# A change to a kernel

A Trainium2 kernel in raw Bass. Each change is traced through the code before it is run; then its result is given, and at the end why.

## The kernel

This version passes the check below. Parts that the changes do not touch are left out, as marked.

~~~python
from contextlib import ExitStack
import concourse.bass as bass
from concourse import mybir
F32 = mybir.dt.float32
F32R = mybir.dt.float32r
BF16 = mybir.dt.bfloat16
I32 = mybir.dt.int32
ALU = mybir.AluOpType
ACT = mybir.ActivationFunctionType
AX = mybir.AxisListType
P = 128
BANK = 512
PADS = P
LN_EPS = 1e-5
LOWEST = -3.0e38
def wait(eng, sem, n):
    if not isinstance(n, int) or n > 0:
        eng.wait_ge(sem, n)
def xattn_moe(nc, x, ctx, Wq, Wk, Wv, Wo, bo, gate_w, gate_b, w1, b1, w3, b3, w2, b2,
              sw1, sb1, sw3, sb3, sw2, sb2, out):
    B, N, D = x.shape
    _, NK, DC = ctx.shape
    INNER = Wq.shape[1]
    DH = 64
    HEADS = INNER // DH
    E, _, H = w1.shape
    TOP = 2
    T = B * N
    NT = T // P
    TPB = N // P
    KD = D // P
    HK = HEADS * NK
    NJ = INNER // P
    BK = B * NK
    KC = [(0, P), (P, DC - P)]
    SCALE = DH ** -0.5
# ... lines 37 to 53 stand in the diff
    def tiles_of(rows):
        return rows[0:T, :].rearrange("(b p j) d -> p b j d", p=P, j=TPB)
    x_tiles = tiles_of(x.rearrange("b n d -> (b n) d"))
    out_tiles = tiles_of(out)
    xn2_dram = nc.dram_tensor("xn2_scratch", [T + PADS, D], F32, kind="Internal").ap()
    acc_dram = [nc.dram_tensor(f"acc{i}_scratch", [T + PADS, D], F32, kind="Internal").ap() for i in range(2)]
    slots_dram = nc.dram_tensor("slots_scratch", [BLOCKS * P, 2], I32, kind="Internal").ap()
    xn2_tiles = tiles_of(xn2_dram)
    acc_tiles = [tiles_of(a) for a in acc_dram]
    stack = ExitStack()
    with stack:
        def sb(name, shape, dt, on=stack):
            return on.enter_context(nc.sbuf_tensor(name, shape, dt))
        def sem(name):
            return stack.enter_context(nc.semaphore(name))
# ... lines 69 to 79 left out
        pre = ExitStack()
# ... lines 81 to 89 left out
        yrow = sb("yrow", [P, YRING, D], F32)
        ws13h = sb("ws13h", [P, KD, 2 * H], F32R)
        ws2h = sb("ws2h", [P, KH, D], F32R)
        raw = ExitStack()
# ... lines 94 to 96 left out
        ws13l = sb("ws13l", [P, KD, 2 * H], F32R)
        ws2l = sb("ws2l", [P, KH, D], F32R)
        bs13 = sb("bs13", [P, 2 * H], F32)
        init = ExitStack()
# ... lines 101 to 111 stand in the diff
        wkl = sb("wkl", [P, 2, INNER], F32R, pre)
# ... lines 113 to 124 stand in the diff
        xTl = sb("xTl", [P, 2, D], F32R, att)
        st1 = sb("st1", [P, 2, 6], F32, att)
        mv1 = sb("mv1", [P, 2, 2], F32, att)
        rs1 = sb("rs1", [P, 2, 2], F32, att)
        nm1 = sb("nm1", [P, 2, 1], F32, att)
        pre = ExitStack()
        raw = ExitStack()
# ... lines 132 to 156 left out
        marked = sb("marked", [P, TOP, 8, E], F32, att)
        mark = sb("mark", [P, TOP, 8, E], F32, att)
        score = sb("score", [P, 8, E], F32, att)
        biased = sb("biased", [P, 8, E], F32, att)
        chosen = sb("chosen", [P, 8 + 1, E], BF16, att)
# ... lines 162 to 167 stand in the diff
        math = ExitStack()
        sb("below_math", [P, (E - 2) * KD * 2 * H], F32, math)
        rest_marked = sb("rest_marked", [P, TOP, NREST, E], F32, math)
        rest_mark = sb("rest_mark", [P, TOP, NREST, E], F32, math)
# ... lines 172 to 177 left out
        passed8 = sb("passed8", [P, NU, E], F32, math)
        begin8 = sb("begin8", [P, NU, E], F32, math)
        units = sb("units", [P, 4, NU], F32, math)
        sums8 = sb("sums8", [P, 3, E], F32, math)
# ... lines 182 to 196 stand in the diff
        hid = sb("hid", [P, 2, H3], F32)
        hTh = sb("hTh", [P, H3], F32R)
        hTl = sb("hTl", [P, H3], F32R)
        uv = sb("uv", [P, 2, H], F32)
        logits = sb("logits", [P, NT, E], F32)
        tri = sb("tri", [P, P], BF16)
# ... lines 203 to 209 left out
        ps = stack.enter_context(nc.psum_tensor("ps", [P, 8, BANK], F32))
        def f32(ap):
            return ap.bitcast(F32)
# ... lines 213 to 236 left out
        pad2_zero = sem("pad2_zero")
        const_ok = sem("const_ok")
        table_out = sem("table_out")
        zero_out = sem("zero_out")
# ... lines 241 to 255 left out
        xTl_ok = sem("xTl_ok")
# ... lines 257 to 267 left out
        O_ok = sem("O_ok")
# ... lines 269 to 276 left out
        xn2_out = sems("xn2_out")
# ... lines 278 to 280 left out
        lg_ok = sem("lg_ok")
        rt = sem("rt")
        rt_sub = sem("rt_sub")
        rt_exp = sem("rt_exp")
        chosen_ok = sem("chosen_ok")
        rank_ok = sem("rank_ok")
        slot_ok = sem("slot_ok")
        eid_ok = sem("eid_ok")
        rank_copied = sem("rank_copied")
        empty_raw = sem("empty_raw")
# ... lines 291 to 298 stand in the diff
        gather_in = [sem(f"gather_in{i}") for i in range(RING)]
        X_ok = sem("X_ok")
# ... lines 301 to 305 left out
        h_ok = sem("h_ok")
        H_ok = sem("H_ok")
# ... lines 308 to 317 stand in the diff
        out_ok = sem("out_ok")
        all_out = sem("all_out")
        y_out = sems("y_out")
        NALL = NT + NU
        def steps(n, lead, lag, body, begun=None):
            for s in range(-lead if begun is None else begun, n + lag):
                body(s, s % 2)
# ... lines 325 to 330 left out
        LAG = 4
        def unit_steps(eng, body, begun=0):
            r0 = (R0 + LAG + RING) // RING * RING
            r1 = r0 + (R1 - r0) // RING * RING
            for s in range(begun, r0):
                body(s, s % RING)
            loop(eng, r0, r1, lambda s, m: body(s, m, True), RING)
            for s in range(r1, NALL + LAG):
# ... lines 339 to 346 stand in the diff
            return len([i for i in range(NALL) if not R0 <= i < R1 and i < t and i % RING == t % RING])
        def has(t, n):
            return not isinstance(t, int) or 0 <= t < n
# ... lines 350 to 370 left out
        def _(sp):
            def tile_step(s, par):
                t = s + 3
                if has(t, NT):
                    wait(sp, xn_ok, t - 1)
                    sp.dma_start(xin[:, (par + 1) % 2, :], x_tiles[:, t // TPB, t % TPB, :]).then_inc(x_in[(par + 1) % 2], 16)
                t = s - 5
                if has(t, NT):
                    wait(sp, xn2_ok, t + 1)
                    sp.dma_start(xn2_tiles[:, t // TPB, t % TPB, :], xn2[:, (par + 1) % 2, :]).then_inc(xn2_out[(par + 1) % 2], 16)
                t = s - 4
                if has(t, NT):
                    wait(sp, x2_ok, t + 1)
                    sp.dma_start(acc_tiles[0][:, t // TPB, t % TPB, :], x2[:, par, :]).then_inc(x2_out[par], 16)
                t = s - 2
                if has(t, NT):
                    wait(sp, x2_ok, t - 1)
                    sp.dma_start(xres[:, par, :], x_tiles[:, t // TPB, t % TPB, :]).then_inc(xres_in[par], 16)
# ... lines 389 to 402 left out
            sp.dma_start(bs13[:, 0:H], sb1.rearrange("(a d) -> a d", a=1).to_broadcast([P, H])).then_inc(small_in, 16)
            sp.dma_start(bs13[:, H:2 * H], sb3.rearrange("(a d) -> a d", a=1).to_broadcast([P, H])).then_inc(small_in, 16)
            sp.dma_start(ws13[:, :, 0:H], sw1.rearrange("(k p) h -> p k h", p=P)).then_inc(sw_in, 16)
            sp.dma_start(ws13[:, :, H:2 * H], sw3.rearrange("(k p) h -> p k h", p=P)).then_inc(sw_in, 16)
            sp.wait_ge(raw2_zero, 1)
            sp.dma_start(ws2[:, 0:KH - 1, :], sw2[0:(KH - 1) * P, :].rearrange("(c p) d -> p c d", p=P)).then_inc(sw_in, 16)
            sp.dma_start(ws2[0:HR, KH - 1, :], sw2[(KH - 1) * P:H, :]).then_inc(sw_in, 16)
            sp.dma_start(ws2[HR:HR + 1, KH - 1, :], sb2.rearrange("(a d) -> a d", a=1)).then_inc(sw_in, 16)
# ... lines 411 to 447 stand in the diff
                                 b[e, :].rearrange("(a h) -> a h", a=1).to_broadcast([P, H])).then_inc(b13_in, 16)
            def unit_slots(u):
# ... lines 450 to 472 stand in the diff
            sp.wait_ge(Y_ok, R1)
# ... lines 474 to 480 stand in the diff
                    sp.dma_start(sums[:, i, q, :, :], acc_tiles[i][:, b, j:j + QUAD, :]).then_inc(sums_in[q], 16)
            for q in range(NT // QUAD):
                b, j = divmod(q * QUAD, TPB)
                sp.wait_ge(out_ok, q + 1)
                sp.dma_start(out_tiles[:, b, j:j + QUAD, :], sums[:, 0, q, :, :]).then_inc(all_out, 16)
            sp.wait_ge(all_out, 16 * (NT // QUAD))
        @block.gpsimd
        def _(pool):
# ... lines 489 to 492 left out
            pool.memset(ws2[:, KH - 1, :], 0.0).then_inc(raw2_zero, 1)
# ... lines 494 to 496 left out
            pool.iota(record[:, :, :, 0].rearrange("p (b j) k -> p b j k", j=TPB), pattern=[[N, B], [1, TPB], [0, TOP]], base=0,
                      channel_multiplier=TPB).then_inc(const_ok, 1)
# ... lines 499 to 503 left out
            def tile_step(s, par):
                t = s + 1
                if has(t, NT):
                    p = (par + 1) % 2
                    wait(pool, mv1_ok, t + 1)
                    wait(pool, xn_ok, t - 1)
                    pool.tensor_tensor(rs1[:, p, 0:1], mv1[:, p, 1:2], eps[:, :], ALU.add).then_inc(eps1_ok, 1)
                    wait(pool, eps1_ok, t + 1)
                    pool.tensor_tensor(rs1[:, p, 1:2], rs1[:, p, 0:1], minus_half[:, :], ALU.pow).then_inc(rstd1_ok, 1)
                    wait(pool, rstd1_ok, t + 1)
                    pool.tensor_scalar(nm1[:, p, :], mv1[:, p, 0:1], rs1[:, p, 1:2], -1.0, ALU.mult,
                                       ALU.mult).then_inc(nm1_ok, 1)
                t = s - 5
                if has(t, NT):
                    p = (par + 1) % 2
                    wait(pool, mv2_ok, t + 1)
                    wait(pool, xn2_ok, t - 1)
                    pool.tensor_tensor(rs2[:, p, 0:1], mv2[:, p, 1:2], eps[:, :], ALU.add).then_inc(eps2_ok, 1)
                    wait(pool, eps2_ok, t + 1)
                    pool.tensor_tensor(rs2[:, p, 1:2], rs2[:, p, 0:1], minus_half[:, :], ALU.pow).then_inc(rstd2_ok, 1)
                    wait(pool, rstd2_ok, t + 1)
                    pool.tensor_scalar(nm2[:, p, :], mv2[:, p, 0:1], rs2[:, p, 1:2], -1.0, ALU.mult,
                                       ALU.mult).then_inc(nm2_ok, 1)
                t = s - 2
                if has(t, NT):
                    p = par
                    wait(pool, inv_ok, t + 1)
                    heads = prob[:, p, :].rearrange("p (h k) -> p h k", k=NK)
                    pool.tensor_tensor(heads, heads, hinv[:, p, :].unsqueeze(2).to_broadcast([P, HEADS, NK]),
                                       ALU.mult).then_inc(norm_ok, 1)
# ... lines 534 to 537 left out
            for c, (kind, j) in enumerate(w_plan):
                if (kind, j) == ("V", 1):
                    pool.wait_ge(bo_hi, 1)
                    pool.tensor_tensor(bol[0:1, :], bo_row[0:1, :], f32(boh[0:1, :]), ALU.subtract).then_inc(bo_lo, 1)
# ... lines 542 to 549 left out
            pool.memset(yrow[:, :, :], 0.0).then_inc(zero_ok, 1)
            pool.memset(ones[:, :], 1.0).then_inc(const_ok, 1)
            pool.memset(tri[:, :], 1.0).then_inc(const_ok, 1)
# ... lines 553 to 555 left out
            pool.iota(unit_no[:, :], pattern=[[1, NU]], base=0, channel_multiplier=0, allow_small_or_imprecise_dtypes=True).then_inc(const_ok, 1)
            pool.iota(carry[:, :], pattern=[[T, E]], base=0, channel_multiplier=0, allow_small_or_imprecise_dtypes=True).then_inc(const_ok, 1)
            pool.iota(region[:, :], pattern=[[T, E]], base=0, channel_multiplier=0, allow_small_or_imprecise_dtypes=True).then_inc(const_ok, 1)
            pool.memset(chosen[:, 8, :], 0.0).then_inc(const_ok, 1)
            pool.wait_ge(const_ok, 14)
            pool.affine_select(out=tri[:, :], in_=tri[:, :], compare_op=ALU.is_gt, fill=0.0, base=0,
# ... lines 562 to 579 stand in the diff
                if s == 4:
                    pool.tensor_tensor(ws13l[:, 1, :], ws13[:, 1, :], f32(ws13h[:, 1, :]), ALU.subtract).then_inc(sw_lo, 1)
                if s == 5:
                    pool.wait_ge(sw_hi, 2)
                    pool.tensor_tensor(ws2l[:, :, :], ws2[:, :, :], f32(ws2h[:, :, :]), ALU.subtract).then_inc(sw_lo, 1)
            pool.wait_ge(table_out, 16)
            steps(NT, 1, 5, begin_step, begun=1)
            for half in xn2_out + x2_out:
# ... lines 588 to 594 stand in the diff
            pool.wait_ge(slot_ok, len(GROUPS) + 1)
            for t in range(*REST):
                for k in range(TOP):
                    scatter_record(t, k)
            def gather(u):
                m = (R0 + u) % RING
                pool.wait_ge(slots_in[u % RING], 16 * (u // RING) + 16)
                pool.wait_ge(X_ok, R0 + u - RING + 1)
                pool.indirect_dma_start(xrow[:, m, :], None, xn2_dram,
                                        bass.IndirectOffsetOnAxis(ap=slots[:, u, 0:1], axis=0)).then_inc(gather_in[m], 16)
            def scatter_add(u):
# ... lines 606 to 608 left out
                pool.indirect_dma_start(acc_dram[u % 2], bass.IndirectOffsetOnAxis(ap=slots[:, u, 0:1], axis=0),
                                        yrow[:, m % YRING, :], None, compute_op=ALU.add).then_inc(y_out[u % 2], 16)
            ahead = RING - 2
# ... lines 612 to 618 stand in the diff
                    gather(u + ahead)
        @block.scalar
        def _(act):
            def tile_step(s, par):
                t = s - 6
                if has(t, NT):
# ... lines 625 to 627 left out
                    act.activation(xn2T[:, p, :], ps[:, 0, 0:D], ACT.Copy).then_inc(xn2T_ok, 1)
                t = s - 5
                if has(t, NT):
# ... lines 631 to 633 left out
                    wait(act, xn2_out[p], before(t))
# ... lines 635 to 672 left out
            def high(kind, j):
                if j < NJ:
                    for sem_in, n in {"K": ((wk_in, 32),), "V": ((wv_in, 32),), "O": ((wo_in, 16),)}[kind]:
                        act.wait_ge(sem_in, n)
                    for out_, in_ in zip(w_pieces(kind, j, "high"), w_pieces(kind, j, "raw")):
                        last = act.activation(out_, in_, ACT.Copy)
                    last.then_inc(pre_w_hi, 1)
            for c, (kind, j, i) in enumerate(plan):
                bank = ps[:, c % 8, :]
# ... lines 682 to 705 left out
                elif kind == "V":
                    if j == 0:
# ... lines 708 to 710 left out
                        act.activation(boh[0:1, :], bo_row[0:1, :], ACT.Copy).then_inc(bo_hi, 1)
# ... lines 712 to 719 left out
                else:
                    leave(c, Uh[:, 2 * i:2 * i + 2, j, :], bank.rearrange("p (b d) -> p b d", b=2)).then_inc(pre_act, 1)
# ... lines 722 to 724 left out
            def zero_rows(rows):
                act.dma_start(rows, yrow[:, 0:rows.shape[1], :]).then_inc(zero_out, 16)
            def begin_step(s, par):
# ... lines 728 to 757 stand in the diff
                    if is_routed(t, routed):
# ... lines 759 to 770 stand in the diff
                if has(t, NALL):
                    p = m % 2
                    wait(act, X_ok, t + 1)
                    wait(act, UV_ok, t - 1)
                    act.activation(uxTh[:, p, :], ps[:, 0, 0:D], ACT.Copy).then_inc(uxTh_ok, 1)
                t = s - 3
                if has(t, NALL):
                    wait(act, H_ok, t + 1)
                    wait(act, Y_ok, t)
                    act.activation(hTh[:, :], ps[:, 5, 0:H3], ACT.Copy).then_inc(hTh_ok, 1)
                t = s - 2
                if has(t, NALL):
# ... lines 783 to 792 stand in the diff
            def heads(ap):
                return ap.rearrange("p (h k) -> p h k", k=NK)
            linked = [0]
            def link(ins):
                linked[0] += 1
                ins.then_inc(rt, 1)
                dve.wait_ge(rt, linked[0])
            def route(stage, g, a, b, marked, mark, score, biased, chosen, v, rank):
                n = b - a
                def over_e(ap):
                    return ap.unsqueeze(2).to_broadcast([P, n, E])
                def over_t(ap):
                    return ap.unsqueeze(1).to_broadcast([P, n, E])
                def best(k):
                    link(dve.tensor_reduce(v[:, 3, :], biased, AX.X, ALU.max))
                    link(dve.tensor_tensor(marked[:, 0, :, :], biased, over_e(v[:, 3, :]), ALU.is_ge))
                    link(dve.tensor_tensor(marked[:, 0, :, :], marked[:, 0, :, :], over_t(pref[:, :]), ALU.mult))
                    link(dve.tensor_reduce(v[:, 3, :], marked[:, 0, :, :], AX.X, ALU.max))
                    link(dve.tensor_tensor(mark[:, k, :, :], marked[:, 0, :, :], over_e(v[:, 3, :]), ALU.is_equal))
                if stage == 0:
                    link(dve.tensor_reduce(v[:, 0, :], logits[:, a:b, :], AX.X, ALU.max))
                    dve.tensor_tensor(marked[:, 0, :, :], logits[:, a:b, :], over_e(v[:, 0, :]), ALU.subtract).then_inc(rt_sub, 1)
                elif stage == 1:
                    dve.wait_ge(rt_exp, g + 1)
                    link(dve.tensor_reduce(v[:, 1, :], score, AX.X, ALU.add))
                    link(dve.reciprocal(v[:, 2, :], v[:, 1, :]))
                    link(dve.tensor_tensor(score, score, over_e(v[:, 2, :]), ALU.mult))
                    link(dve.tensor_tensor(biased, score, over_t(gateb_bc[:, :]), ALU.add))
                elif stage == 2:
                    best(0)
                elif stage == 3:
                    link(dve.scalar_tensor_tensor(out=biased, in0=mark[:, 0, :, :], scalar=LOWEST, in1=biased,
                                                  op0=ALU.mult, op1=ALU.add))
                    best(1)
                elif stage == 4:
                    dve.tensor_tensor(chosen[:, 0:n, :], mark[:, 0, :, :], mark[:, 1, :, :], ALU.add).then_inc(chosen_ok, 1)
                    link(dve.tensor_tensor(marked, mark, score.unsqueeze(1).to_broadcast([P, TOP, n, E]), ALU.mult))
                    link(dve.tensor_reduce(record[:, a:b, :, 1].rearrange("p t k -> p k t").bitcast(F32), marked, AX.X, ALU.add))
                else:
                    link(dve.tensor_tensor(biased, rank[:, 0:n, :], over_t(carry[:, :]), ALU.add))
                    link(dve.tensor_tensor(carry[:, :], rank[:, n, :], carry[:, :], ALU.add))
                    link(dve.tensor_tensor(marked, mark, biased.unsqueeze(1).to_broadcast([P, TOP, n, E]), ALU.mult))
                    link(dve.tensor_reduce(v[:, 4:6, :], marked, AX.X, ALU.add))
                    dve.tensor_copy(slot[:, :, a:b], v[:, 4:6, :]).then_inc(slot_ok, 1)
            def tile_step(s, par):
# ... lines 838 to 858 left out
                if has(t, NT):
# ... lines 860 to 867 left out
                    dve.tensor_tensor(heads(prob[:, p, 0:HS * NK]), scores[:, 0:HS, :],
                                      hmax[:, p, 0:HS].unsqueeze(2).to_broadcast([P, HS, NK]),
                                      ALU.subtract).then_inc(sub_ok, 1)
                t = s
                if has(t, NT):
# ... lines 873 to 875 left out
                    dve.tensor_tensor(xTl[:, p, :], ps[:, 0, 0:D], f32(xTh[:, p, :]), ALU.subtract).then_inc(xTl_ok, 1)
                t = s - 3
                if has(t, NT):
                    p = (par + 1) % 2
                    for h in range(2):
                        cols = slice(h * BANK, (h + 1) * BANK)
                        wait(dve, pTh_ok, 2 * t + h + 1)
                        dve.tensor_tensor(pTl[:, p, cols], ps[:, 3 + h, :], f32(pTh[:, p, cols]),
                                          ALU.subtract).then_inc(pTl_ok, 1)
# ... lines 885 to 891 stand in the diff
                    wait(dve, O_ok, t + 1)
                    wait(dve, xres_in[p], before(t) + 16)
                    wait(dve, x2_out[p], before(t))
                    wait(dve, xn2_ok, t - 1)
                    dve.tensor_tensor(x2[:, p, :], ps[:, 5, 0:D], xres[:, p, :], ALU.add).then_inc(x2_ok, 1)
# ... lines 897 to 902 left out
            dve.tensor_scalar(empty[:, :, 0], empty[:, :, 0], P - 1, T, ALU.bitwise_and, ALU.bitwise_or).then_inc(empty_ok, 1)
# ... lines 904 to 912 left out
            for c, (kind, j, i) in enumerate(plan):
                bank = ps[:, c % 8, :]
# ... lines 915 to 941 left out
            def begin_step(s, par):
                tile_step(s, par)
                for g, (a, b) in enumerate(GROUPS):
                    stage = s - (b + 6)
                    if stage == 0 and g == 0:
                        dve.wait_ge(const_ok, 16)
# ... lines 948 to 964 stand in the diff
                    wait(dve, uxTh_ok, t + 1)
                    wait(dve, UV_ok, t - 1)
                    dve.tensor_tensor(uxTl[:, p, :], ps[:, 0, 0:D], f32(uxTh[:, p, :]), ALU.subtract).then_inc(uxTl_ok, 1)
                t = s - 3
                if has(t, NALL):
                    wait(dve, hTh_ok, t + 1)
                    wait(dve, Y_ok, t)
                    dve.tensor_tensor(hTl[:, :], ps[:, 5, 0:H3], f32(hTh[:, :]), ALU.subtract).then_inc(hTl_ok, 1)
                t = s - 1
                if has(t, NALL):
# ... lines 975 to 983 left out
                    wait(dve, z_ok, t)
                    dve.tensor_tensor(uv[:, :, :], ps[:, 1 + 2 * p:3 + 2 * p, 0:H], bias, ALU.add).then_inc(bias_ok, 1)
# ... lines 986 to 993 stand in the diff
                    dve.wait_ge(sums_in[q], 32)
                    if q < NA // QUAD:
                        dve.tensor_tensor(both[0], both[0], both[1], ALU.add).then_inc(out_ok, 1)
                    else:
                        z0 = (q - NA // QUAD) * QUAD
                        dve.tensor_tensor(both[0], both[0], both[1], ALU.add).then_inc(sums_ok, 1)
                        dve.wait_ge(sums_ok, q - NA // QUAD + 1)
# ... lines 1001 to 1013 stand in the diff
            def rest(stage):
                route(stage, len(GROUPS), REST[0], REST[1], rest_marked[:, :, :, :], rest_mark[:, :, :, :], rest_score[:, :, :],
                      rest_biased[:, :, :], rest_chosen[:, :, :], rest_v[:, :, :],
                      ps[:, 7, 0:(NREST + 1) * E].rearrange("p (t e) -> p t e", e=E))
# ... lines 1018 to 1020 left out
            dve.wait_ge(rank_ok, len(GROUPS) + 1)
# ... lines 1022 to 1025 left out
            passed, begun, local, block_no = (units[:, i, :] for i in range(4))
# ... lines 1027 to 1048 left out
        def _(pe):
# ... lines 1050 to 1058 left out
            for c, (kind, j, i) in enumerate(plan):
                cols = slice(j * P, (j + 1) * P)
                bank = ps[:, c % 8, :]
# ... lines 1062 to 1082 left out
                else:
                    pe.wait_ge(pre_w_lo, w_number["O", j] + 1)
                    pe.wait_ge(pre_dve, number["V", j, 0] + 1)
                    for b in range(2):
# ... lines 1087 to 1089 left out
                        if j == 0:
                            pe.wait_ge(bo_lo, 1)
                            pe.matmul(bank[:, b * D:(b + 1) * D], head0[0:1, :], boh[0:1, :], start=False, stop=False)
                            last = pe.matmul(bank[:, b * D:(b + 1) * D], head0[0:1, :], bol[0:1, :], start=False, stop=True)
                last.then_inc(pre_pe, 1)
            pe.wait_ge(pre_act, NPRE)
# ... lines 1096 to 1102 stand in the diff
                                     chosen[:, t:t + 1, :].to_broadcast([P, n - t, E]), start=False, stop=(t == n - 1),
                                     skip_group_check=True)
                return last
            def tile_step(s, par):
# ... lines 1107 to 1113 left out
                if has(t, NT):
                    wait(pe, xTl_ok, t + 1)
# ... lines 1116 to 1126 left out
                if has(t, NT):
                    scores(t, (par + 1) % 2, 1).then_inc(S_ok, 1)
                t = s
                if has(t, NT):
                    p = par
                    wait(pe, xn_ok, t + 1)
                    wait(pe, xTl_ok, t)
                    wait(pe, lg_ok, t - 5)
# ... lines 1135 to 1138 left out
                if has(t, NT):
                    p = (par + 1) % 2
                    wait(pe, norm_ok, t + 1)
                    for h in range(2):
                        wait(pe, pTl_ok, 2 * t + h - 1)
                        for i in range(NJ // 2):
                            j = h * (NJ // 2) + i
                            last = pe.transpose(ps[:, 3 + h, i * P:(i + 1) * P], prob[:, p, j * P:(j + 1) * P], ident[:, :])
                        last.then_inc(PT_ok, 1)
# ... lines 1148 to 1154 stand in the diff
                    p = par
                    b = t // TPB
                    wait(pe, pTl_ok, 2 * t + 2)
                    wait(pe, x2_ok, t)
                    product(ps[:, 5, 0:D],
                            lambda k, part: (pTh, pTl)[part][:, p, k * P:(k + 1) * P],
                            lambda k, part: (Uh, Ul)[part][:, bass.ds(b, 1), k, :].rearrange("p a d -> p (a d)"),
                            NJ).then_inc(O_ok, 1)
                t = s - 5
                if has(t, NT):
                    p = (par + 1) % 2
                    wait(pe, xn2_ok, t + 1)
                    wait(pe, lg_ok, t)
                    wait(pe, xTl_ok, s + 1 if has(s, NT) else NT)
                    for g, (a, b) in enumerate(GROUPS):
                        if s == b + 6 + STAGES - 1:
                            pe.wait_ge(rank_copied, g + 1)
# ... lines 1172 to 1175 left out
            def unit_step(s, m, routed=None):
# ... lines 1177 to 1179 left out
                    return parts[part][:, bass.ds(e, 1), k, cols].rearrange("p a n -> p (a n)")
                e_uv = e_y = None
# ... lines 1182 to 1188 stand in the diff
                    if e_uv is None:
                        both = pe.value_load(step_experts[0:1, bass.ds(s - R0, 1)], min_val=0, max_val=E * E - 1)
                    e_y = both // E
                t = s - 4
                if has(t, NALL):
                    p = m % 2
                    wait(pe, hTl_ok, t + 1)
# ... lines 1196 to 1202 stand in the diff
                    product(ps[:, 6 + p, 0:D],
                            lambda k, part: (hTh, hTl)[part][:, k * P:(k + 1) * P],
                            lambda k, part: weights(w2s, e_y, k, part, slice(0, D)), KH).then_inc(Y_ok, 1)
                t = s
                if has(t, NALL):
                    if is_routed(t, routed):
                        wait(pe, gather_in[m], 16 * ((t - R0) // RING) + 16)
# ... lines 1210 to 1260 left out
~~~

## The check

Each version is built for the chip and then run in the instruction-level simulator with its race detector on. The run must end, and the outputs must be finite and agree with the reference within bounds. A version can fail by a data race, a semaphore race, a deadlock, NaN or inf, wrong values, a read of memory that it has not written, or a refusal by the build. The simulator fills memory that was never written with NaN and refuses most reads of bytes that still belong to an earlier tile.

## Change 1, to the kernel above

~~~diff
--- before.py
+++ after.py
@@ -37,17 +37,18 @@
     HS = 8
     H3 = 3 * P
     KH = H3 // P
+    EARLY13, EARLY2 = 5, 6
     HR = H - (KH - 1) * P
     NU = TOP * NT + E - 1
     RING = 8
     YRING = 4
     QUAD = 4
-    NA = 20
+    NA = 16
     NB = NT - NA
     R0, R1 = NA, NA + NU
-    GROUPS = ((0, 8), (8, 16))
-    REST = (16, NT)
-    NREST = NT - 16
+    GROUPS = ((0, 8), (8, 16), (16, 22))
+    REST = (22, NT)
+    NREST = NT - 22
     STAGES = 6
     BLOCKS = E * NT + E
     assert HK == 2 * BANK and BK == 2 * P and D == 2 * P and NK == 64 and HR < P
@@ -101,11 +102,11 @@
         empty = sb("empty", [P, BLOCKS, 2], I32, init)
         init.close()
         att = ExitStack()
-        Ah = sb("Ah", [P, B, KD, HK], F32R, att)
-        Al = sb("Al", [P, B, KD, HK], F32R, att)
         pre = ExitStack()
+        sb("A_of_batch0", [P, 2 * KD * HK], F32, pre)
         wq_sb = sb("wq_sb", [P, KD, INNER], F32, pre)
         wkh = sb("wkh", [P, 2, INNER], F32R, pre)
+        sb("A_of_batch1", [P, 2 * KD * HK], F32, pre)
         raw = ExitStack()
         wk_raw = sb("wk_raw", [P, 2, INNER], F32, raw)
         raw.close()
@@ -113,12 +114,14 @@
         wqTh = sb("wqTh", [P, 2, D], F32R, pre)
         wqTl = sb("wqTl", [P, 2, D], F32R, pre)
         kTh = sb("kTh", [P, 2, 2, BK], F32R, pre)
+        sb("A_of_batch2", [P, 2 * KD * HK], F32, pre)
         kTl = sb("kTl", [P, 2, 2, BK], F32R, pre)
         ctx_sb = sb("ctx_sb", [P, 2, DC], F32, pre)
         zeros = sb("zeros", [P, 2 * 2 * BK], F32, pre)
         pre.close()
-        Uh = sb("Uh", [P, B, NJ, D], F32R, att)
-        Ul = sb("Ul", [P, B, NJ, D], F32R, att)
+        AU = sb("AU", [P, B, 4, KD * HK], F32R, att)
+        Ah, Al = (AU[:, :, i, :].rearrange("p b (k n) -> p b k n", k=KD) for i in (0, 1))
+        Uh, Ul = (AU[:, :, i, :].rearrange("p b (j d) -> p b j d", j=NJ) for i in (2, 3))
         xin = sb("xin", [P, 2, D], F32, att)
         xn = sb("xn", [P, 2, D], F32, att)
         xTh = sb("xTh", [P, 2, D], F32R, att)
@@ -162,6 +165,15 @@
         rank = sb("rank", [P, 8 + 1, E], F32, att)
         gv = sb("gv", [P, 6, 8], F32, att)
         att.close()
+        raw = ExitStack()
+        w13_raw = sb("w13_raw", [P, E, KD, 2 * H], F32, raw)
+        w2_raw = sb("w2_raw", [P, E, KH, D], F32, raw)
+        raw.close()
+        tail = ExitStack()
+        zrow = sb("zrow", [P, NB, D], F32, tail)
+        tail.close()
+        w13l = sb("w13l", [P, E, KD, 2 * H], F32R)
+        w2l = sb("w2l", [P, E, KH, D], F32R)
         tail = ExitStack()
         sums = sb("sums", [P, 2, NT // QUAD, QUAD, D], F32, tail)
         tail.close()
@@ -182,15 +194,6 @@
         math.close()
         w13h = sb("w13h", [P, E, KD, 2 * H], F32R)
         w2h = sb("w2h", [P, E, KH, D], F32R)
-        raw = ExitStack()
-        w2_raw = sb("w2_raw", [P, E, KH, D], F32, raw)
-        w13_raw = sb("w13_raw", [P, E, KD, 2 * H], F32, raw)
-        raw.close()
-        w2l = sb("w2l", [P, E, KH, D], F32R)
-        tail = ExitStack()
-        zrow = sb("zrow", [P, NB, D], F32, tail)
-        tail.close()
-        w13l = sb("w13l", [P, E, KD, 2 * H], F32R)
         b13 = sb("b13", [P, E, 2 * H], F32)
         uxTh = sb("uxTh", [P, 2, D], F32R)
         uxTl = sb("uxTl", [P, 2, D], F32R)
@@ -291,8 +294,10 @@
         empty_ok = sem("empty_ok")
         scat_out = [sem(f"scat_out{k}") for k in range(TOP)]
         slots_in = [sem(f"slots_in{i}") for i in range(RING)]
-        raw_in = [sem(f"raw_in{e}") for e in range(E)]
-        w_hi = sem("w_hi")
+        raw13_in = [sem(f"raw13_in{e}") for e in range(E)]
+        raw2_in = [sem(f"raw2_in{e}") for e in range(E)]
+        w13_hi = sem("w13_hi")
+        w2_hi = sem("w2_hi")
         w_lo = sem("w_lo")
         b13_in = sem("b13_in")
         xrow_in = [sem(f"xrow_in{i}") for i in range(RING)]
@@ -308,10 +313,9 @@
         hTh_ok = sem("hTh_ok")
         hTl_ok = sem("hTl_ok")
         Y_ok = sem("Y_ok")
-        x2_in = [sem(f"x2_in{i}") for i in range(YRING)]
-        sum_row_ok = sem("sum_row_ok")
+        shared_row_ok = sem("shared_row_ok")
         y_ok = sem("y_ok")
-        sum_row_out = [sem(f"sum_row_out{i}") for i in range(YRING)]
+        shared_row_out = [sem(f"shared_row_out{i}") for i in range(YRING)]
         z_row_ok = sem("z_row_ok")
         sums_in = [sem(f"sums_in{q}") for q in range(NT // QUAD)]
         sums_ok = sem("sums_ok")
@@ -339,8 +343,6 @@
                 body(s, s % RING)
         def is_routed(t, routed):
             return R0 <= t < R1 if isinstance(t, int) else routed
-        def is_shared(t, routed):
-            return has(t, NALL) and not is_routed(t, routed)
         def shared_tile(t):
             return t if t < R0 else t - NU
         def loads_before(t):
@@ -411,37 +413,40 @@
             tile_step(-1, 1)
             sp.wait_ge(pre_pe, NPRE)
             sp.wait_ge(pre_dve, NPRE)
-            steps(NT, 3, 5, tile_step, begun=0)
+            def load_w13(e):
+                sp.wait_ge(O_ok, TPB if e < EARLY13 else 2 * TPB)
+                sp.dma_start(w13_raw[:, e, :, 0:H], w1[e, :, :].rearrange("(k p) h -> p k h", p=P)).then_inc(raw13_in[e], 16)
+                sp.dma_start(w13_raw[:, e, :, H:2 * H], w3[e, :, :].rearrange("(k p) h -> p k h", p=P)).then_inc(raw13_in[e], 16)
+            def load_w2(e):
+                sp.wait_ge(pad2_zero, 1 if e < EARLY2 else 2)
+                sp.dma_start(w2_raw[:, e, 0:KH - 1, :], w2[e, 0:(KH - 1) * P, :].rearrange("(c p) d -> p c d", p=P)).then_inc(raw2_in[e], 16)
+                sp.dma_start(w2_raw[0:HR, e, KH - 1, :], w2[e, (KH - 1) * P:H, :]).then_inc(raw2_in[e], 16)
+                sp.dma_start(w2_raw[HR:HR + 1, e, KH - 1, :], b2[e, :].rearrange("(a d) -> a d", a=1)).then_inc(raw2_in[e], 16)
+            def begin_step(s, par):
+                tile_step(s, par)
+                if s in (13, 14, 15, 16, 17):
+                    load_w13(s - 13)
+                if s in (21, 22, 23):
+                    load_w13(s - 16)
+                if 24 <= s < 24 + EARLY2:
+                    load_w2(s - 24)
+                if s in (31, 32):
+                    load_w2(s - 25)
+                if s == 20:
+                    for half in xn2_out:
+                        sp.wait_ge(half, 16 * RING // 2)
+                    for t in range(RING):
+                        shared_x(t)
             def shared_x(t):
                 m, i = t % RING, shared_tile(t)
                 wait(sp, X_ok, t - RING + 1)
                 sp.dma_start(xrow[:, m, :], xn2_tiles[:, i // TPB, i % TPB, :]).then_inc(xrow_in[m], 16)
-            def shared_x2(t):
-                m = t % YRING
-                wait(sp, sum_row_out[m], 16 * (t // YRING))
-                sp.dma_start(yrow[:, m, :], acc_tiles[0][:, t // TPB, t % TPB, :]).then_inc(x2_in[m], 16)
-            def shared_sum(t):
-                m = t % YRING
-                sp.wait_ge(sum_row_ok, t + 1)
-                sp.dma_start(acc_tiles[0][:, t // TPB, t % TPB, :], yrow[:, m, :]).then_inc(sum_row_out[m], 16)
+            steps(NT, 3, 5, begin_step, begun=0)
             for half in xn2_out + x2_out:
                 sp.wait_ge(half, before(NT))
-            sp.wait_ge(zero_out, 176)
-            for t in range(RING):
-                shared_x(t)
-                if t < YRING:
-                    shared_x2(t)
             sp.wait_ge(O_ok, NT)
             sp.wait_ge(lg_ok, NT)
             sp.wait_ge(x2_ok, NT)
-            for e in range(E):
-                sp.dma_start(w13_raw[:, e, :, 0:H], w1[e, :, :].rearrange("(k p) h -> p k h", p=P)).then_inc(raw_in[e], 16)
-                sp.dma_start(w13_raw[:, e, :, H:2 * H], w3[e, :, :].rearrange("(k p) h -> p k h", p=P)).then_inc(raw_in[e], 16)
-                sp.dma_start(w2_raw[:, e, 0:KH - 1, :], w2[e, 0:(KH - 1) * P, :].rearrange("(c p) d -> p c d", p=P)).then_inc(raw_in[e], 16)
-                if e == 0:
-                    sp.wait_ge(pad2_zero, 1)
-                sp.dma_start(w2_raw[0:HR, e, KH - 1, :], w2[e, (KH - 1) * P:H, :]).then_inc(raw_in[e], 16)
-                sp.dma_start(w2_raw[HR:HR + 1, e, KH - 1, :], b2[e, :].rearrange("(a d) -> a d", a=1)).then_inc(raw_in[e], 16)
             for e in range(E):
                 for i, b in enumerate((b1, b3)):
                     sp.dma_start(b13[:, e, i * H:(i + 1) * H],
@@ -450,23 +455,12 @@
                 wait(sp, slots_in[u % RING], 16 * (u // RING))
                 row = sp.value_load(unit_row[0:1, u:u + 1], min_val=0, max_val=(BLOCKS - 1) * P)
                 sp.dma_start(slots[:, u, :], slots_dram[bass.ds(row, P), :]).then_inc(slots_in[u % RING], 16)
-            for s in range(4, NA + LAG + 1):
-                if s == NA - 4:
-                    sp.wait_ge(eid_ok, 1)
-                    for half in scat_out:
-                        sp.wait_ge(half, 16 * NT)
-                    for u in range(RING):
-                        unit_slots(u)
-                t = s + 4
-                if RING <= t < NA:
-                    shared_x(t)
-                t = s - 5
-                if 0 <= t < NA:
-                    shared_sum(t)
-                t = s - 2
-                if YRING <= t < NA:
-                    shared_x2(t)
-            for u in range(RING, NU):
+            for t in range(RING, NA):
+                shared_x(t)
+            sp.wait_ge(eid_ok, 1)
+            for half in scat_out:
+                sp.wait_ge(half, 16 * NT)
+            for u in range(NU):
                 unit_slots(u)
             for t in range(R1, NALL):
                 shared_x(t)
@@ -474,7 +468,7 @@
             sp.wait_ge(y_out[0], 16 * len(range(0, NU, 2)))
             sp.wait_ge(y_out[1], 16 * len(range(1, NU, 2)))
             for m in range(YRING):
-                sp.wait_ge(sum_row_out[m], 16 * len(range(m, NA, YRING)))
+                sp.wait_ge(shared_row_out[m], 16 * len(range(m, NA, YRING)))
             for q in range(NT // QUAD):
                 b, j = divmod(q * QUAD, TPB)
                 for i in range(2):
@@ -562,18 +556,28 @@
                                pattern=[[1, P]], channel_multiplier=-1).then_inc(const_ok, 1)
             pool.affine_select(out=upto[:, :, :], in_=upto[:, :, :], compare_op=ALU.is_ge, fill=0.0, base=0,
                                pattern=[[1, E], [-1, E]], channel_multiplier=0).then_inc(const_ok, 1)
+            def scattered_by(step):
+                done = 0
+                for s in range(step + 1):
+                    routed = max([b for _, b in GROUPS if b + 6 + STAGES <= s], default=0)
+                    done = min(routed, done + (1 if s < NT else 2))
+                return done
             def scatter_record(t, k):
                 wait(pool, scat_out[k], 16 * t)
                 pool.indirect_dma_start(slots_dram, bass.IndirectOffsetOnAxis(ap=slot[:, k, t:t + 1], axis=0),
                                         record[:, t, k, :], None).then_inc(scat_out[k], 16)
             def begin_step(s, par):
                 tile_step(s, par)
-                for g, (a, b) in enumerate(GROUPS):
-                    t = a + s - (b + 6 + STAGES)
-                    if a <= t < b:
-                        pool.wait_ge(slot_ok, g + 1)
-                        for k in range(TOP):
-                            scatter_record(t, k)
+                for t in range(scattered_by(s - 1), scattered_by(s)):
+                    pool.wait_ge(slot_ok, 1 + [t < b for a, b in GROUPS].index(True))
+                    for k in range(TOP):
+                        scatter_record(t, k)
+                if s == 22:
+                    pool.wait_ge(O_ok, 2 * TPB)
+                    pool.memset(w2_raw[:, 0:EARLY2, KH - 1, :], 0.0).then_inc(pad2_zero, 1)
+                if s == 30:
+                    pool.wait_ge(O_ok, 3 * TPB)
+                    pool.memset(w2_raw[:, EARLY2:E, KH - 1, :], 0.0).then_inc(pad2_zero, 1)
                 if s == 3:
                     pool.wait_ge(sw_hi, 1)
                     pool.tensor_tensor(ws13l[:, 0, :], ws13[:, 0, :], f32(ws13h[:, 0, :]), ALU.subtract)
@@ -588,7 +592,6 @@
                 pool.wait_ge(half, before(NT))
             pool.wait_ge(O_ok, NT)
             pool.wait_ge(lg_ok, NT)
-            pool.memset(w2_raw[:, :, KH - 1, :], 0.0).then_inc(pad2_zero, 1)
             pool.memset(hid[:, :, H:H3], 0.0).then_inc(hid_one, 1)
             pool.wait_ge(hid_one, 1)
             pool.memset(hid[:, :, H:H + 1], 1.0).then_inc(hid_one, 1)
@@ -612,7 +615,7 @@
             for u in range(ahead):
                 gather(u)
             for m in range(YRING):
-                pool.wait_ge(sum_row_out[m], 16 * len(range(m, NA, YRING)))
+                pool.wait_ge(shared_row_out[m], 16 * len(range(m, NA, YRING)))
             for u in range(NU):
                 scatter_add(u)
                 if u + ahead < NU:
@@ -728,30 +731,43 @@
                 for g, (a, b) in enumerate(GROUPS):
                     if s == b + 6 + 1:
                         act.wait_ge(rt_sub, g + 1)
-                        act.activation(score[:, :, :], marked[:, 0, :, :], ACT.Exp).then_inc(rt_exp, 1)
+                        act.activation(score[:, 0:b - a, :], marked[:, 0, 0:b - a, :], ACT.Exp).then_inc(rt_exp, 1)
                 tile_step(s, par)
+                if 31 <= s < 31 + EARLY13:
+                    high13(s - 31)
                 if s == 1:
                     act.wait_ge(sw_in, 80)
                     act.activation(ws13h[:, :, :], ws13[:, :, :], ACT.Copy).then_inc(sw_hi, 1)
                 if s == 2:
                     act.activation(ws2h[:, :, :], ws2[:, :, :], ACT.Copy).then_inc(sw_hi, 1)
-                if s < 9:
-                    zero_rows(acc_dram[1].rearrange("(p n) d -> p n d", p=P)[:, 4 * s:min(4 * s + 4, NT + 1), :])
-                if s in (9, 10):
-                    zero_rows((acc_dram[0], xn2_dram)[s - 9][T:T + PADS, :].unsqueeze(1))
+                if s < NB // QUAD:
+                    b, j = divmod(NA + s * QUAD, TPB)
+                    zero_rows(acc_tiles[1][:, b, j:j + QUAD, :])
+                if 8 <= s < 11:
+                    zero_rows((acc_dram[0], xn2_dram, acc_dram[1])[s - 8][T:T + PADS, :].unsqueeze(1))
+            def high13(e):
+                act.wait_ge(raw13_in[e], 32)
+                if e < EARLY13:
+                    act.wait_ge(O_ok, 3 * TPB)
+                if e == E - 2:
+                    act.wait_ge(eid_ok, 1)
+                for k in range(KD):
+                    act.activation(w13h[:, e, k, :], w13_raw[:, e, k, :], ACT.Copy).then_inc(w13_hi, 1)
+            def high2(e):
+                act.wait_ge(raw2_in[e], 48)
+                flat = [a[:, e, :, :].rearrange("p c d -> p (c d)") for a in (w2h, w2_raw)]
+                act.activation(flat[0], flat[1], ACT.Copy).then_inc(w2_hi, 1)
             act.wait_ge(zero_ok, 1)
             steps(NT, 1, 6, begin_step, begun=0)
             act.wait_ge(rt_sub, len(GROUPS) + 1)
             act.activation(rest_score[:, :, :], rest_marked[:, 0, :, :], ACT.Exp).then_inc(rt_exp, 1)
-            def high(e):
-                act.wait_ge(raw_in[e], 80)
-                if e == E - 2:
-                    act.wait_ge(eid_ok, 1)
-                for k in range(KD):
-                    act.activation(w13h[:, e, k, :], w13_raw[:, e, k, :], ACT.Copy).then_inc(w_hi, 1)
-                flat = [a[:, e, :, :].rearrange("p c d -> p (c d)") for a in (w2h, w2_raw)]
-                act.activation(flat[0], flat[1], ACT.Copy).then_inc(w_hi, 1)
+            def shared_z(t):
+                act.wait_ge(shared_row_ok, t + 1)
+                act.dma_start(acc_tiles[1][:, t // TPB, t % TPB, :], yrow[:, t % YRING, :]).then_inc(shared_row_out[t % YRING], 16)
             def unit_step(s, m, routed=None):
+                t = s - 5
+                if isinstance(t, int) and 0 <= t < NA:
+                    shared_z(t)
                 t = s - 4
                 if has(t, NALL):
                     y = m % YRING
@@ -759,12 +775,16 @@
                         u = t - R0
                         wait(act, Y_ok, t + 1)
                         if isinstance(u, int) and u < YRING:
-                            act.wait_ge(sum_row_out[y], 16 * len(range(y, NA, YRING)))
+                            act.wait_ge(shared_row_out[y], 16 * len(range(y, NA, YRING)))
                         else:
                             wait(act, y_out[m % 2], 16 * ((s - R0 - 6) // 2))
                         act.activation(yrow[:, y, :], ps[:, 6 + m % 2, 0:D], ACT.Copy,
                                        scale=slots[:, bass.ds(u, 1), 1].bitcast(F32)).then_inc(y_ok, 1)
-                    elif t >= R1:
+                    elif t < R0:
+                        wait(act, Y_ok, t + 1)
+                        wait(act, shared_row_out[y], 16 * (t // YRING))
+                        act.activation(yrow[:, y, :], ps[:, 6 + m % 2, 0:D], ACT.Copy).then_inc(shared_row_ok, 1)
+                    else:
                         wait(act, Y_ok, t + 1)
                         act.activation(zrow[:, t - R1, :], ps[:, 6 + m % 2, 0:D], ACT.Copy).then_inc(z_row_ok, 1)
                 t = s
@@ -783,10 +803,14 @@
                     p = m % 2
                     wait(act, z_ok, t + 1)
                     act.activation(hid[:, p, 0:H], hid[:, p, 0:H], ACT.Silu).then_inc(h_ok, 1)
-                if isinstance(s, int) and 2 <= s < 2 + E:
-                    high(s - 2)
+                if isinstance(s, int) and 1 <= s < 1 + E // 2:
+                    high2(2 * s - 2)
+                    high2(2 * s - 1)
+                if isinstance(s, int) and 5 <= s < 5 + E - EARLY13:
+                    high13(s - 5 + EARLY13)
             act.wait_ge(lg_ok, NT)
             act.wait_ge(hid_one, 2)
+            act.wait_ge(zero_out, 16 * (NB // QUAD + 3))
             unit_steps(act, unit_step)
         @block.vector
         def _(dve):
@@ -885,7 +909,7 @@
                 for g, (a, b) in enumerate(GROUPS):
                     if s == b + 6 + STAGES - 1:
                         dve.wait_ge(rank_ok, g + 1)
-                        dve.tensor_copy(rank[:, :, :].rearrange("p t e -> p (t e)"), ps[:, 0, 0:(b - a + 1) * E]).then_inc(rank_copied, 1)
+                        dve.tensor_copy(rank[:, 0:b - a + 1, :].rearrange("p t e -> p (t e)"), ps[:, 0, 0:(b - a + 1) * E]).then_inc(rank_copied, 1)
                 t = s - 4
                 if has(t, NT):
                     p = par
@@ -948,17 +972,25 @@
                     if stage == STAGES - 1:
                         dve.wait_ge(rank_copied, g + 1)
                     if 0 <= stage < STAGES:
-                        route(stage, g, a, b, marked[:, :, :, :], mark[:, :, :, :], score[:, :, :], biased[:, :, :],
-                              chosen[:, :, :], gv[:, :, :], rank[:, :, :])
+                        n = b - a
+                        if stage == 0 and n < 8:
+                            link(dve.memset(chosen[:, n, :], 0.0))
+                        route(stage, g, a, b, marked[:, :, 0:n, :], mark[:, :, 0:n, :], score[:, 0:n, :], biased[:, 0:n, :],
+                              chosen[:, :, :], gv[:, :, 0:n], rank[:, :, :])
+                if 33 <= s < 33 + EARLY13:
+                    low13(s - 33)
+            def low13(e):
+                for k in range(KD):
+                    wait(dve, w13_hi, KD * e + k + 1)
+                    last = dve.tensor_tensor(w13l[:, e, k, :], w13_raw[:, e, k, :], f32(w13h[:, e, k, :]), ALU.subtract)
+                last.then_inc(w_lo, 1)
+            def low2(e):
+                wait(dve, w2_hi, e + 1)
+                flat = [a[:, e, :, :].rearrange("p c d -> p (c d)") for a in (w2l, w2_raw, w2h)]
+                dve.tensor_tensor(flat[0], flat[1], f32(flat[2]), ALU.subtract).then_inc(w_lo, 1)
             dve.wait_ge(small_in, 80)
             steps(NT, 2, 6, begin_step, begun=0)
             def unit_step(s, m, routed=None):
-                t = s - 4
-                if is_shared(t, routed) and t < R0:
-                    p, y = m % 2, m % YRING
-                    wait(dve, Y_ok, t + 1)
-                    wait(dve, x2_in[y], 16 * (t // YRING) + 16)
-                    dve.tensor_tensor(yrow[:, y, :], ps[:, 6 + p, 0:D], yrow[:, y, :], ALU.add).then_inc(sum_row_ok, 1)
                 t = s
                 if has(t, NALL):
                     p = m % 2
@@ -986,8 +1018,10 @@
                     wait(dve, bias_ok, t + 1)
                     wait(dve, H_ok, t - 1)
                     dve.tensor_tensor(hid[:, p, 0:H], uv[:, 0, :], uv[:, 1, :], ALU.mult).then_inc(z_ok, 1)
-                if isinstance(s, int) and 5 <= s < 5 + 2 * E and s % 2:
-                    low(s // 2 - 2)
+                if isinstance(s, int) and 4 <= s < 4 + E:
+                    low2(s - 4)
+                if isinstance(s, int) and 4 + E <= s < 4 + E + E - EARLY13:
+                    low13(s - 4 - E + EARLY13)
                 q = s - NALL - LAG + NT // QUAD if isinstance(s, int) else -1
                 if q >= 0:
                     both = [sums[:, i, q, :, :].rearrange("p a d -> p (a d)") for i in range(2)]
@@ -1001,13 +1035,6 @@
                         dve.wait_ge(z_row_ok, z0 + QUAD)
                         dve.tensor_tensor(both[0], both[0], zrow[:, z0:z0 + QUAD, :].rearrange("p a d -> p (a d)"),
                                           ALU.add).then_inc(out_ok, 1)
-            def low(e):
-                for k in range(KD):
-                    wait(dve, w_hi, 3 * e + k + 1)
-                    dve.tensor_tensor(w13l[:, e, k, :], w13_raw[:, e, k, :], f32(w13h[:, e, k, :]), ALU.subtract)
-                wait(dve, w_hi, 3 * e + 3)
-                flat = [a[:, e, :, :].rearrange("p c d -> p (c d)") for a in (w2l, w2_raw, w2h)]
-                dve.tensor_tensor(flat[0], flat[1], f32(flat[2]), ALU.subtract).then_inc(w_lo, 1)
             dve.wait_ge(lg_ok, NT)
             dve.wait_ge(O_ok, NT)
             link(dve.memset(rest_chosen[:, NREST, :], 0.0))
@@ -1096,7 +1123,7 @@
             pe.wait_ge(pre_dve, NPRE)
             pe.wait_ge(small_in, 80)
             def ranks(bank, chosen, n):
-                pe.matmul(ps[:, bank, 0:(n + 1) * E], tri[:, :], chosen[:, :, :].rearrange("p t e -> p (t e)"), start=True, stop=False,
+                pe.matmul(ps[:, bank, 0:(n + 1) * E], tri[:, :], chosen[:, 0:n + 1, :].rearrange("p t e -> p (t e)"), start=True, stop=False,
                           skip_group_check=True)
                 for t in range(n):
                     last = pe.matmul(ps[:, bank, (t + 1) * E:(n + 1) * E], ones[:, :],
@@ -1148,7 +1175,8 @@
                 for g, (a, b) in enumerate(GROUPS):
                     if s == b + 6 + STAGES - 1:
                         pe.wait_ge(chosen_ok, g + 1)
-                        pe.wait_ge(xTl_ok, s + 1)
+                        pe.wait_ge(xTl_ok, min(s + 1, NT))
+                        pe.wait_ge(lg_ok, s - 5)
                         ranks(0, chosen, b - a).then_inc(rank_ok, 1)
                 t = s - 4
                 if has(t, NT):
@@ -1182,7 +1210,7 @@
                 if is_routed(s - 1, routed):
                     if isinstance(s, int) and s - 1 == R0:
                         pe.wait_ge(eid_ok, 1)
-                        pe.wait_ge(w_lo, E)
+                        pe.wait_ge(w_lo, 2 * E)
                     both = pe.value_load(step_experts[0:1, bass.ds(s - R0, 1)], min_val=0, max_val=E * E - 1)
                     e_uv = both % E
                 if is_routed(s - 4, routed):
@@ -1196,7 +1224,7 @@
                     if is_routed(t - 2, routed):
                         wait(pe, y_ok, t - 1 - R0)
                     elif t < R0 + 2:
-                        wait(pe, sum_row_ok, t - 1)
+                        wait(pe, shared_row_ok, t - 1)
                     else:
                         wait(pe, z_row_ok, t - 1 - R1)
                     w2s = (w2h, w2l) if is_routed(t, routed) else (ws2h, ws2l)
~~~

### Trace

1. Hunks in diff order.
 - Constants: NA 20→16, third group (16,22), REST (22,NT), EARLY13=5, EARLY2=6.
 - SBUF: one `AU` holds Ah, Al, Uh, Ul per batch, with spacer tiles in `pre`. `w13_raw`, `w2_raw`, `zrow`, `w13l`, `w2l` move to the base of `att`, ahead of `sums`, math and `w13h`.
 - Semaphores: `raw13_in`, `raw2_in`, `w13_hi`, `w2_hi`, `shared_row_ok`, `shared_row_out`. `x2_in` goes.
 - SP: weight loads and eight `shared_x` move into the begin steps.
 - Pool: scatter schedule, two `pad2_zero` memsets.
 - ACT: fewer zero DMAs, `high13`/`high2`, shared rows stored to acc1.
 - DVE: group size n, `low13`/`low2`, no shared sum.
 - PE: slices of `chosen`, new waits, `w_lo` 2E.

2. Sizes. HK=1024, NK=64 and D=256 give HEADS=16, NJ=8, BK=256, B=4. The load steps give E=8. Tiles per batch TPB=8 and NT=32 fit steps 13..32 and QUAD. H is not printed; HR<128 bounds it, and 341 is taken for the layout. AU is 4·2048·4=32768 B per batch, 131072 B in all, equal to the four old tensors.

3. Do the spacers keep A clear of `pre`? Offsets: A0 0–16384, wq_sb to 24576, wkh to 32768, A1 to 49152, wkl to 57344, wqTh/wqTl to 61440, kTh to 65536, A2 to 81920, kTl to 86016, then ctx_sb and zeros (at most 6 KiB). The end is below 98304. Each A of batches 0..2 sits exactly on its spacer, and batch 3 is beyond `pre`. U lands on spent `pre` tiles, written in the last plan phase; the printed `leave(c, Uh...)` evacuates a PE product of that phase. PE executes matmuls in program order, so earlier reads of wq, wk and k operands are finished by then. The body of `leave` is left out.

4. Weight overlays. An expert of w13_raw is 2·2·341·4=5456 B. Experts 0..4 end at 27280, inside batch 0: `O_ok, TPB`. Experts 5..7 end at 43648, inside batch 1: `2 * TPB`. w2_raw is 3072 B per expert from 43648; experts 0..5 end at 62080 (batch 1), and the pool memset follows `O_ok, 2 * TPB`. Expert 7 ends at 68224, in batch 2; its memset and load follow `O_ok, 3 * TPB`. A product's O is later on PE than its scores, so A is dead too. w13h starts at 68224; five experts end at 95504, below 98304, and `high13` waits for O_ok 24. That order is closed.

5. Do l tiles match raw tiles? w13l and w2l start at the same base in the same order, so the subtraction is in place. `low13` waits for w13_hi 2e+k+1, when ACT has read the same slice. The raw13 count is two DMAs = 32 and raw2 is three = 48, both full totals, with one semaphore per expert.

6. Math area: below_math is 6·5456 B, so math tiles lie under w13h[6..7]. NREST shrinks 16→10, so they shrink. high2 writes w2h beyond them, as the old `high(0)` did before eid_ok; w13h[6] waits for `eid_ok`. `rest` starts after `O_ok, NT`. Zrow (16384 B) covers w13l experts 0..3 and is written after Y_ok R1+1, when the last routed UV has been issued and completed in PE order. sums (65536 B from 68224) stays within w13h+w2h, loaded after `Y_ok, R1`.

7. Third group. Stages run at s=14..19, 22..27, 28..33; none overlap. For n=6, `link(dve.memset(chosen[:, n, :], 0.0))` at s=28 follows DVE's wait for rank_ok 2 at s=27, so PE has finished reading chosen. It is linked, and chosen_ok 3 follows. `ranks` reads 0:7, rank copies 56 columns into 0:7, and `rank[:, n, :]` is row 6. ACT exponentiates the same six rows.

8. PE at s=33: `min(s + 1, NT)` is 32 and lg_ok 28. Would lg_ok 28 block? At s<32 the tile transpose already demands lg_ok s−5 earlier in the same step, so the same position is safe; ACT handles t=s−6 first. DVE's line for logits is left out. The wait protects bank 0 once no transpose runs.

9. `scattered_by`: 20..27 gives 8, 28..31 gives 12, s=32 gives 14, 33:16, 34: min(22,18)=18, 35:20, 36:22. Pool's last step is 36, and REST begins at 22. The slot_ok index gives 1, 2, 3; group 3 arrives from DVE s=33.

10. SP at s=20 waits 64 on each xn2_out half. Can an overlapped DMA fill the count? The xn2 buffer is reused only after `xn2_out[p], before(t)`, so only one DMA per half is in flight, and 64 means four landed. Tiles 0..7 are then stored. xrow's declaration is left out; it cannot be placed from the printed lines. SP has passed pre_pe and pre_dve.

11. Zero DMAs: 4+3=7, ACT waits 112. They read yrow, and ACT writes yrow only afterwards. They cover acc1 tiles 16..31 and three pads. The removed SP wait of 176 guarded SP's yrow loads, now gone. Gather u=0 needs X_ok 9, and PE reaches tile 8 only through ACT's unit steps past the 112 wait, so xn2 pads are ordered.

12. Shared rows: tile t copied at step t+4 after 16·(t//4); its store is issued at step t+5. t=0 waits 0; t=4 waits 16, whose store went out at step 5; t=15 stores at s=20, before the dynamic loop at r0=24. u=0..3 are static (s=20..23) and wait for all stores. Pool waits for the same before scatter_add. PE: Y16 waits shared_row_ok 15, Y17 waits 16, Y18 moves to y_ok; the same bank is freed each time. The result for t<16 is acc0 (x2) + acc1 (shared); for the rest zrow is added.

13. Deadlock? The first six gathers need X_ok up to 14, met by shared tiles. PE s=17 wants w_lo 16: low13 five in begin (s=33..37), low2 at 4..11, low13 5..7 at 12..14, total 16. ACT: high2 pairs at s=1..4, high13 at 5..7, with eid_ok now needed at s=6 rather than 8. DVE's eid lines and the PE's rest ranks are left out; the printed DVE flow puts `rest` and `rank_ok` before the end, and nothing printed shows eid depending on ACT's step 7. SP waits eid_ok only after shared tiles 8..15 are issued.

14. R0=16: m=u%8, and y_out parity is preserved. (u−2)//2 earlier scatters covers u−4. xrow reload and `loads_before` use the same residues. Final q=4..7 waits z_row_ok 4..16, all produced by s=106.

15. No fault follows from printed lines. The riskiest access is the early weight load over AU, closed by `sp.wait_ge(O_ok, TPB if e < EARLY13 else 2 * TPB)` and the batch-aligned layout. Remaining doubt lies in xrow's place and the eid_ok wait at ACT step 6. A pass is forecast.

Verdict before the run: it passes the check (chance of passing: 77 in 100).

### Result

The version passed the check. It also gave the right result on a Trainium2 chip.

## Why change 1 passed

A near version deadlocked:

~~~text
DeadlockException: Deadlock detected!
simulate(): machine quiescent with 11 timeline(s) still parked — deadlock:
  Core 0: PL waits for an instruction of its own.
  The program has branches, so an instruction said to be still to come may never run.
  Core 0: PL is stuck at I-2304 (RegisterMove, just before kernel.py:561): scat_out0 (Sem179) is 240 and must be >= 256. PL I-2305 (DMACopy, kernel.py:561) would add 16, but comes 1 instruction after this wait, on the same engine; 16 more instructions would add to it.
[cut]
~~~

From that version to this one:

~~~diff
--- before.py
+++ after.py
@@ -557,4 +557,10 @@
             pool.affine_select(out=upto[:, :, :], in_=upto[:, :, :], compare_op=ALU.is_ge, fill=0.0, base=0,
                                pattern=[[1, E], [-1, E]], channel_multiplier=0).then_inc(const_ok, 1)
+            def scattered_by(step):
+                done = 0
+                for s in range(step + 1):
+                    routed = max([b for _, b in GROUPS if b + 6 + STAGES <= s], default=0)
+                    done = min(routed, done + (1 if s < NT else 2))
+                return done
             def scatter_record(t, k):
                 wait(pool, scat_out[k], 16 * t)
@@ -563,10 +569,8 @@
             def begin_step(s, par):
                 tile_step(s, par)
-                for g, (a, b) in enumerate(GROUPS):
-                    t = a + s - (b + 6 + STAGES)
-                    if a <= t < b:
-                        pool.wait_ge(slot_ok, g + 1)
-                        for k in range(TOP):
-                            scatter_record(t, k)
+                for t in range(scattered_by(s - 1), scattered_by(s)):
+                    pool.wait_ge(slot_ok, 1 + [t < b for a, b in GROUPS].index(True))
+                    for k in range(TOP):
+                        scatter_record(t, k)
                 if s == 22:
                     pool.wait_ge(O_ok, 2 * TPB)
@@ -592,9 +596,4 @@
             pool.wait_ge(hid_one, 1)
             pool.memset(hid[:, :, H:H + 1], 1.0).then_inc(hid_one, 1)
-            for g, (a, b) in enumerate(GROUPS):
-                pool.wait_ge(slot_ok, g + 1)
-                for t in range(max(a, a + NT + 5 - (b + 6 + STAGES)), b):
-                    for k in range(TOP):
-                        scatter_record(t, k)
             pool.wait_ge(slot_ok, len(GROUPS) + 1)
             for t in range(*REST):
~~~

The risky place is Pool's scatter order. `scatter_record(t, k)` first runs `wait(pool, scat_out[k], 16 * t)`, so the Pool stream must issue records in ascending t: record t can pass only after t earlier ones on the same semaphore. That rule comes from the kernel's own code, and the message confirms it.

The near version issued one tile per group per step, `t = a + s - (b + 6 + STAGES)`. Group (8, 16) ran over s=28..35, while group (16, 22) began at s=34. At s=34 the loop scattered tile 14, then tile 16. Tile 16 needs 256, but tiles 0..14 give 15·16=240, exactly the message's numbers. Tile 15 would come only at s=35, behind the wait on the same engine, so Pool stops for ever.

The passing kernel of before had only groups (0, 8) and (8, 16), running over s=20..27 and 28..35, with no overlap.

Here `for t in range(scattered_by(s - 1), scattered_by(s)):` walks a single rising counter: 12 by s=31, then 14, 16, 18, 20 and 22 by s=36. No tile is skipped or reordered. `done + (1 if s < NT else 2)` also finishes all 22 in the begin steps, so the tail loop could go and `for t in range(*REST):` continues at 22.

The trace in hindsight. The forecast was right. Step 9 decided the scatter order: its counts 8, 12, 14, 16, 18, 20, 22 recompute correctly. It never set them against `wait(pool, scat_out[k], 16 * t)`, the wait that makes the order matter, and step 15 named the weight load as the riskiest access instead. The simulator result settles its doubts about xrow's place and the earlier eid_ok wait for this run. Steps 3, 10 and 13 leaned on left-out lines (`leave`, xrow's declaration, the eid lines), and step 2 took H as 341.

To carry over. When a group is added or resized in a staggered schedule whose items wait on a cumulative count that they raise themselves on one engine, list the issue order step by step across groups and check that each item's required count comes only from items issued earlier on that engine.
